# Four normalised spectral-mixing and MLP layers plus a top-k gated branch

A Trainium2 kernel in raw Bass, and a series of changes to it. Each change is traced through the code, then its result is given.

The kernel normalises x into `x_stream`, then computes a top-k gated branch for 16 tiles of 128 rows and keeps it in `acc`. Four layers of four turns follow, one turn per batch entry; three layers run in a `Fori` loop and the last is written out after it. In each turn TensorE does the transposes and matmuls into `ps_t`, `ps_qkv`, `ps_spec`, `ps_out` and `ps_fc`, ScalarE copies and applies table functions, VectorE does products and normalisation, GpSimd does differences, cross terms and inverse deviations, and SyncE moves the data. Each `slot` but the last two starts the front part of the turn two ahead while it finishes its own turn. Every order between engines comes from named semaphores with cumulative counts, which in the turns are mostly computed by `Turn.count` from layer and turn.

## The inputs

The reference program's inputs, by name, type and shape:

~~~text
L0_attn_x: float32 [4, 512, 128]
L0_attn_ln1_w: float32 [4, 128]
L0_attn_ln1_b: float32 [4, 128]
L0_attn_attn_w: float32 [4, 128, 384]
L0_attn_attn_b: float32 [4, 384]
L0_attn_aproj_w: float32 [4, 128, 128]
L0_attn_aproj_b: float32 [4, 128]
L0_attn_ln2_w: float32 [4, 128]
L0_attn_ln2_b: float32 [4, 128]
L0_attn_fc_w: float32 [4, 128, 512]
L0_attn_fc_b: float32 [4, 512]
L0_attn_mproj_w: float32 [4, 512, 128]
L0_attn_mproj_b: float32 [4, 128]
L0_ffn_weight: float32 [128, 128]
L0_ffn_bias: float32 [128]
L0_ffn_so_conv_w: float32 [32, 4]
L0_ffn_so_conv_b: float32 [32]
L0_ffn_so_gamma: float32 [32]
L0_ffn_so_beta: float32 [32]
L0_ffn_so_lin_w: float32 [128, 32]
L0_ffn_so_lin_b: float32 [128]
L0_ffn_si_conv_w: float32 [32, 4]
L0_ffn_si_conv_b: float32 [32]
L0_ffn_si_gamma: float32 [32]
L0_ffn_si_beta: float32 [32]
L0_ffn_si_lin_w: float32 [128, 32]
L0_ffn_si_lin_b: float32 [128]
~~~

## The kernel

This version passes the check below.

~~~python
from contextlib import ExitStack
import numpy as np
import concourse.bass as bass
from concourse import mybir
F32 = mybir.dt.float32
ALU = mybir.AluOpType
ACT = mybir.ActivationFunctionType
P = 128
B, S, E = 4, 512, 128
H, HD = 16, 8
LAYERS = 4
T = S // P
NT = B * T
FF = 4 * E
FK = FF // P
G = E // 4
TOPK = 32
EPS = 1e-5
TURN = 6.283185
INV_TURN = 1.0 / (2.0 * np.pi)
ROUND = 12582912.0
SELECTED = -3.0e38
NPAR = 11
LN1W, LN1B, QKVB, LN2W, LN2B, FCB = 0, 1, 2, 5, 6, 7
C_R, C_ID, C_GAIN, C_GROUP = 0, 128, 256, 768
NCONST = C_GROUP + G
def shape_constants():
    def cas(n):
        a = 2.0 * np.pi * np.outer(np.arange(n), np.arange(n)) / n
        return np.cos(a) + np.sin(a)
    c = np.zeros((P, NCONST), np.float64)
    c[:, C_R:C_R + E] = np.kron(cas(H), cas(HD)) / np.sqrt(E)
    c[:, C_ID:C_ID + P] = np.eye(P)
    kh = np.fft.fftfreq(H)[:, None, None]
    kd = np.fft.fftfreq(HD)[None, :, None]
    ks = np.fft.fftfreq(S)[None, None, :]
    km = np.sqrt(ks ** 2 + kh ** 2 + kd ** 2 + 1e-10)
    gain = np.cos(np.arctan(np.log(km + 1e-10))).reshape(E, S)
    lam = np.arange(S) / S
    t = np.arange(S) * 0.1
    mod = np.sin(t + lam) * np.cos(t - 2.0 * lam + 0.5 * lam ** 2)
    c[:, C_GAIN:C_GAIN + S] = gain * (1.0 + 0.1 * mod)
    c[:, C_GROUP:C_GROUP + G] = (np.arange(P)[:, None] // 4 == np.arange(G)[None, :])
    return c.astype(np.float32)
class Turn:
    def __init__(self, layer, k):
        self.layer = layer + k // B if isinstance(layer, int) or k >= B else layer
        self.base, self.k = layer, k
        self.b = k % B
        self.par = k % 2
        self.tiles = slice(T * self.b, T * self.b + T)
    def count(self, per=1, plus=0):
        return self.base * (B * per) + (self.k * per + plus)
    def pairs(self, per, plus=0):
        return self.base * (B // 2 * per) + (self.k // 2 * per + plus)
def build(nc, t, consts, out):
    with ExitStack() as ctx:
        def sb(name, shape, dt=F32):
            return ctx.enter_context(nc.sbuf_tensor(name, shape, dt))
        def psum(name, shape):
            return ctx.enter_context(nc.psum_tensor(name, shape, F32))
        def sem(name):
            return ctx.enter_context(nc.semaphore(name))
        const = sb("const", [P, NCONST])
        hartley = const[:, C_R:C_R + E]
        ident = const[:, C_ID:C_ID + P]
        gain = const[:, C_GAIN:C_GAIN + S]
        group = const[:, C_GROUP:C_GROUP + G]
        neg_hartley = sb("neg_hartley", [P, E])
        ones_row = sb("ones_row", [P, P])
        pause = sb("pause", [P, 1])
        eps_tile = sb("eps_tile", [P, T])
        minus_half = sb("minus_half", [P, NT])
        x_in = sb("x_in", [P, NT, E])
        x_stream = sb("x_stream", [P, NT, E])
        acc = sb("acc", [P, NT, E])
        par_rows = sb("par_rows", [LAYERS * NPAR, P])
        par_all = sb("par_all", [P, LAYERS * NPAR])
        par_pre = sb("par_pre", [P, LN2W])
        par_post = sb("par_post", [P, NPAR - LN2W])
        out_bias = sb("out_bias", [P, 2, LAYERS * E])
        w_qkv_raw = sb("w_qkv_raw", [P, 3 * E])
        w_qkv = sb("w_qkv", [P, 3, E])
        w_fc = sb("w_fc", [P, FF])
        w_mlp = sb("w_mlp", [P, LAYERS * FK * E])
        w_proj = sb("w_proj", [P, LAYERS * E])
        w_rproj = sb("w_rproj", [P, LAYERS * E])
        stats0 = sb("stats0", [P, NT, 6])
        stats1 = sb("stats1", [P, NT, 6])
        stats2 = sb("stats2", [P, NT, 6])
        meanvar0 = sb("meanvar0", [P, NT, 2])
        var_eps0 = sb("var_eps0", [P, NT])
        rstd0 = sb("rstd0", [P, NT])
        meanvar = sb("meanvar", [P, 2, NT, 2])
        var_eps = sb("var_eps", [P, 2, NT])
        rstd = sb("rstd", [P, 2, NT])
        normed = sb("normed", [P, 2, T, E])
        h1 = sb("h1", [P, S])
        h2 = sb("h2", [P, S])
        quat = sb("quat", [P, 2, 4, 3, S])
        turns = sb("turns", [P, 3, S])
        frac = sb("frac", [P, 3, S])
        square = sb("square", [P, 4, S])
        four_p = sb("four_p", [P, 4, S])
        triple = sb("triple", [P, 4, S])
        dprod = sb("dprod", [P, S])
        prod_a = sb("prod_a", [P, 2, S])
        prod_b = sb("prod_b", [P, 2, S])
        prod_c = sb("prod_c", [P, 2, S])
        cross_a = sb("cross_a", [P, 2, S])
        cross_b = sb("cross_b", [P, 2, S])
        filtered = sb("filtered", [P, S])
        hidden = sb("hidden", [P, FK, S])
        result = sb("result", [P, 2, T, E])
        xT = hidden
        conv_col = sb("conv_col", [P, 2])
        w_conv = sb("w_conv", [P, 2 * G])
        bott = sb("bott", [2 * G, 4])
        conv_out = triple[0:2 * G]
        gate = four_p[0:2 * G + 1]
        lin_rows = sb("lin_rows", [P, 2 * G])
        w_lin = sb("w_lin", [2 * G + 1, 2 * E])
        w_ffn = sb("w_ffn", [P, E])
        ffn_bias = sb("ffn_bias", [P, E])
        bn_stats = sb("bn_stats", [2 * G, B, 6])
        bn_mv = sb("bn_mv", [2 * G, 2])
        bn_sc = sb("bn_sc", [2 * G, 4])
        top = sb("top", [P, 2, 2, 8])
        logits = sb("logits", [P, 2, 2, E])
        left = sb("left", [P, 2, 2, E])
        neg_max = sb("neg_max", [P, 2, 2])
        expd = sb("expd", [P, 2, 2, E])
        esum = sb("esum", [P, 2, 2])
        rsum = sb("rsum", [P, 2, 2])
        kept = sb("kept", [P, 2, 2, E])
        branch = sb("branch", [P, 2, E])
        branch_x = sb("branch_x", [P, 2, E])
        sparse = sb("sparse", [P, 2, E])
        sparseT = sb("sparseT", [P, 2, E])
        ps_t = psum("ps_t", [P, S])
        ps_qkv = psum("ps_qkv", [P, 3, S])
        ps_spec = psum("ps_spec", [P, S])
        ps_out = psum("ps_out", [P, S])
        ps_fc = psum("ps_fc", [P, 2, S])
        s = {name: sem(name) for name in (
            "x0_in x1_in x2_in x3_in const_in par_in wproj_in wqkv_in wqkv_sb wfc_in wmlp_in obias_in conv_in lin_in "
            "bott_in ffnw_in linb_in out0_out out1_out rolled0 rolled1 "
            "const_made zeroed neg_made par_ps par_sb rproj_ps rproj_sb convw_made linT_ps linT_sb gate_ones "
            "s0_raw s0_mv s0_eps s0_rstd x0_ready xt_ps xt_sb conv_ps conv_sb bn_raw bn_mv_r bn_eps_r bn_rstd "
            "bn_scale_r bn_ms_r bn_shift gated logits_ps logits_sb full_ps topped negmax_r exped rsum_r kept_r branched "
            "sparsed branch_xed sparse_ps sparse_sb in_ps acc_made m8_r mr_r "
            "ln1_raw ln1_stats ln1_eps ln1_rstd ln1_norm t1_ps h1_sb qkv_ps qkv_sb diffed turned rounded fraced "
            "cosined par_pre_r par_post_r "
            "squared d_r u_r c0_r c1a_r zy_r zz_r c1_r pa_r pb_r pc_r c23_r crossa_r crossed tripled "
            "spec_ps filter_sb attn_ps x_mid ln2_raw ln2_stats ln2_eps ln2_rstd ln2_norm t2_ps h2_sb fc_ps "
            "gelued mlp_ps x_ready acc_mid resulted"
        ).split()}
        tiled = lambda ap: ap.rearrange("(b t p) e -> b p t e", t=T, p=P)
        x_dram = tiled(t["L0_attn_x"].rearrange("b s e -> (b s) e"))
        out_dram = tiled(out.rearrange("b s e -> (b s) e"))
        qkv_w_dram = t["L0_attn_attn_w"]
        fc_w_dram = t["L0_attn_fc_w"]
        block = ctx.enter_context(nc.Block())
        @block.sync
        def _(sp):
            for b in range(B):
                sp.dma_start(x_in[:, T * b:T * b + T, :], x_dram[b]).then_inc(s[f"x{b}_in"], 16)
                if b == 0:
                    sp.dma_start(const[:, :], consts).then_inc(s["const_in"], 16)
            for row, name in ((LN1W, "ln1_w"), (LN1B, "ln1_b"), (LN2W, "ln2_w"), (LN2B, "ln2_b")):
                sp.dma_start(par_rows[row:row + NPAR * (LAYERS - 1) + 1:NPAR, :],
                             t["L0_attn_" + name]).then_inc(s["par_in"], 16)
            for j in range(3):
                sp.dma_start(
                    par_rows[QKVB + j:QKVB + j + NPAR * (LAYERS - 1) + 1:NPAR, :].rearrange("l (h d) -> l h d", d=HD),
                    t["L0_attn_attn_b"].rearrange("l (h j d) -> j l h d", j=3, d=HD)[j]).then_inc(s["par_in"], 16)
            for k in range(FK):
                sp.dma_start(par_rows[FCB + k:FCB + k + NPAR * (LAYERS - 1) + 1:NPAR, :],
                             t["L0_attn_fc_b"][:, k * P:(k + 1) * P]).then_inc(s["par_in"], 16)
            sp.dma_start(w_qkv_raw[:, :], qkv_w_dram[0]).then_inc(s["wqkv_in"], 16)
            for g, name in enumerate(("so", "si")):
                sp.dma_start(conv_col[:, g:g + 1],
                             t[f"L0_ffn_{name}_conv_w"].rearrange("g (f o) -> (g f) o", o=1)).then_inc(s["conv_in"], 16)
                for c, vec in enumerate(("conv_b", "gamma", "beta")):
                    sp.dma_start(bott[g * G:(g + 1) * G, c:c + 1],
                                 t[f"L0_ffn_{name}_{vec}"].rearrange("(g o) -> g o", o=1)).then_inc(s["bott_in"], 16)
                sp.dma_start(lin_rows[:, g * G:(g + 1) * G], t[f"L0_ffn_{name}_lin_w"]).then_inc(s["lin_in"], 16)
            sp.dma_start(w_ffn[:, :], t["L0_ffn_weight"]).then_inc(s["ffnw_in"], 16)
            sp.wait_ge(s["gate_ones"], 1)
            sp.dma_start(ffn_bias[0:1, :], t["L0_ffn_bias"].rearrange("(o e) -> o e", o=1)).then_inc(s["ffnw_in"], 16)
            for g, name in enumerate(("so", "si")):
                sp.dma_start(w_lin[2 * G:2 * G + 1, g * E:(g + 1) * E],
                             t[f"L0_ffn_{name}_lin_b"].rearrange("(o e) -> o e", o=1)).then_inc(s["linb_in"], 16)
            sp.dma_start(w_proj[:, :].rearrange("p (l e) -> p l e", l=LAYERS),
                         t["L0_attn_aproj_w"].rearrange("l i e -> i l e")).then_inc(s["wproj_in"], 16)
            sp.dma_start(out_bias[0:1, 0, :], t["L0_attn_aproj_b"].rearrange("(o l) e -> o (l e)", o=1)).then_inc(s["obias_in"], 16)
            sp.dma_start(out_bias[0:1, 1, :], t["L0_attn_mproj_b"].rearrange("(o l) e -> o (l e)", o=1)).then_inc(s["obias_in"], 16)
            sp.dma_start(w_fc[:, :], fc_w_dram[0]).then_inc(s["wfc_in"], 16)
            sp.dma_start(w_mlp[:, :].rearrange("p (l k e) -> p l k e", l=LAYERS, k=FK),
                         t["L0_attn_mproj_w"].rearrange("l (k p) e -> p l k e", p=P)).then_inc(s["wmlp_in"], 16)
            def roll(n):
                q, r = quat[:, n.par, 0], quat[:, n.par, 2]
                sp.wait_ge(s["qkv_sb"], n.count(3, 3))
                done = s[f"rolled{n.par}"]
                sp.dma_start(r[HD:P], q[0:P - HD]).then_inc(done, 16)
                sp.dma_start(r[0:HD], q[P - HD:P]).then_inc(done, 16)
            roll(Turn(0, 0))
            roll(Turn(0, 1))
            def slot(m, more):
                n = Turn(m.base, m.k + 2)
                if n.k < B or more:
                    roll(n)
                if more and m.k == 1:
                    sp.wait_ge(s["wqkv_sb"], m.base + 1)
                    sp.dma_start(w_qkv_raw[:, :], qkv_w_dram[bass.ds(m.base + 1, 1)].rearrange("o p n -> p (o n)")).then_inc(s["wqkv_in"], 16)
                if more and m.k == B - 1:
                    sp.wait_ge(s["fc_ps"], m.base * (FK * B) + FK * B)
                    sp.dma_start(w_fc[:, :], fc_w_dram[bass.ds(m.base + 1, 1)].rearrange("o p n -> p (o n)")).then_inc(s["wfc_in"], 16)
            with sp.Fori(0, LAYERS - 1) as layer:
                for k in range(B):
                    slot(Turn(layer, k), True)
            for k in range(B):
                slot(Turn(LAYERS - 1, k), False)
            for b in range(B):
                sp.wait_ge(s["resulted"], b + 1)
                sp.dma_start(out_dram[b], result[:, b % 2]).then_inc(s[f"out{b % 2}_out"], 16)
            for par in range(2):
                sp.wait_ge(s[f"out{par}_out"], 32)
        @block.tensor
        def _(pe):
            def transposes(dst, src):
                for i in range(T):
                    last = pe.transpose(dst[:, i * P:(i + 1) * P], src[:, i], ident)
                return last
            pe.wait_ge(s["const_in"], 16)
            pe.wait_ge(s["par_in"], 11 * 16)
            pe.transpose(ps_spec[:, 0:LAYERS * NPAR], par_rows[:, :],
                         const[0:LAYERS * NPAR, C_ID:C_ID + LAYERS * NPAR]).then_inc(s["par_ps"], 1)
            pe.wait_ge(s["lin_in"], 32)
            pe.transpose(ps_out[0:2 * G, 0:P], lin_rows[:, :], ident).then_inc(s["linT_ps"], 1)
            for b in range(B):
                pe.wait_ge(s["x0_ready"], b + 1)
                if b:
                    pe.wait_ge(s["xt_sb"], b)
                transposes(ps_t, x_stream[:, T * b:T * b + T]).then_inc(s["xt_ps"], 1)
                pe.wait_ge(s["xt_sb"], b + 1)
                if b == 0:
                    pe.wait_ge(s["convw_made"], 1)
                if b >= 2:
                    pe.wait_ge(s["conv_sb"], b - 1)
                pe.matmul(ps_fc[0:2 * G, b % 2], w_conv[:, :], xT[:, b], start=True, stop=True).then_inc(s["conv_ps"], 1)
            def front(n):
                pe.wait_ge(s["ln1_norm"], n.count(1, 1))
                if isinstance(n.base, int) and n.base == 0 and n.k < 2:
                    pe.wait_ge(s["xt_sb"], B)
                if n.k:
                    pe.wait_ge(s["h1_sb"], n.count(1, 0))
                transposes(ps_t, normed[:, 0]).then_inc(s["t1_ps"], 1)
                pe.wait_ge(s["h1_sb"], n.count(1, 1))
                pe.wait_ge(s["wqkv_sb"], n.layer + 1)
                for j in range(3):
                    if n.k:
                        pe.wait_ge(s["qkv_sb"], n.count(3, j - 2))
                    pe.matmul(ps_qkv[:, j], w_qkv[:, j], h1[:, :], start=True, stop=True).then_inc(s["qkv_ps"], 1)
            front(Turn(0, 0))
            front(Turn(0, 1))
            pe.wait_ge(s["ffnw_in"], 32)
            pe.wait_ge(s["linT_sb"], 2)
            pe.wait_ge(s["linb_in"], 32)
            pe.wait_ge(s["gated"], 1)
            pe.wait_ge(s["gate_ones"], 1)
            pe.wait_ge(s["qkv_sb"], 6)
            def scores(i):
                b, c = i // T, (i % T) * P
                if i >= 2:
                    pe.wait_ge(s["logits_sb"], i - 1)
                    pe.wait_ge(s["branched"], i - 1)
                pe.matmul(ps_qkv[:, i % 2, 0:2 * E], gate[:, b, c:c + P], w_lin[:, :], start=True, stop=True).then_inc(s["logits_ps"], 1)
                pe.matmul(ps_fc[:, i % 2, 0:E], xT[:, b, c:c + P], w_ffn[:, :], start=True, stop=True).then_inc(s["full_ps"], 1)
            scores(0)
            for i in range(NT):
                if i + 1 < NT:
                    scores(i + 1)
                pe.wait_ge(s["sparsed"], i + 1)
                pe.wait_ge(s["sparse_sb"], i) if i else None
                pe.transpose(ps_t[:, 0:P], sparse[:, i % 2], ident).then_inc(s["sparse_ps"], 1)
                pe.wait_ge(s["sparse_sb"], i + 1)
                if i:
                    pe.wait_ge(s["acc_made"], i)
                pe.matmul(ps_out[:, 0:E], ones_row[:, :], ffn_bias[:, :], start=True, stop=False)
                pe.matmul(ps_out[:, 0:E], sparseT[:, i % 2], w_ffn[:, :], start=False, stop=True).then_inc(s["in_ps"], 1)
            pe.wait_ge(s["wproj_in"], 16)
            pe.matmul(ps_spec[:, :], hartley, w_proj[:, :], start=True, stop=True).then_inc(s["rproj_ps"], 1)
            pe.wait_ge(s["rproj_sb"], 1)
            pe.wait_ge(s["obias_in"], 32)
            pe.wait_ge(s["wmlp_in"], 16)
            pe.wait_ge(s["neg_made"], 1)
            pe.wait_ge(s["acc_made"], NT)
            def output(n, which, pieces, lhs):
                bias = out_bias[:, which, bass.ds(n.layer * E, E)]
                bias = bias.rearrange("p (o e) -> p o e", o=1).broadcast_to((P, T, E))
                pe.matmul(ps_out[:, :].rearrange("p (t e) -> p t e", t=T), ones_row[:, :], bias, start=True, stop=False,
                          skip_group_check=True)
                for i in range(T):
                    for k, w in enumerate(pieces):
                        last = pe.matmul(ps_out[:, i * E:(i + 1) * E], lhs(k, i), w, start=False,
                                         stop=(k == len(pieces) - 1), skip_group_check=True)
                return last
            def slot(m, more):
                pe.wait_ge(s["tripled"], m.count(1, 1))
                for j in range(4):
                    last = pe.matmul(ps_spec[:, :], neg_hartley[:, :] if j else hartley, triple[:, j],
                                     start=(j == 0), stop=(j == 3))
                last.then_inc(s["spec_ps"], 1)
                if m.k + 2 < B or more:
                    front(Turn(m.base, m.k + 2))
                pe.wait_ge(s["filter_sb"], m.count(1, 1))
                pe.wait_ge(s["x_ready"], m.count(1, B))
                output(m, 0, [w_rproj[:, bass.ds(m.layer * E, E)]],
                       lambda k, i: filtered[:, i * P:(i + 1) * P]).then_inc(s["attn_ps"], 1)
                pe.wait_ge(s["ln2_norm"], m.count(1, 1))
                pe.wait_ge(s["h1_sb"], m.count(1, 3) if (m.k + 2 < B or more) else LAYERS * B)
                transposes(ps_t, normed[:, 1]).then_inc(s["t2_ps"], 1)
                pe.wait_ge(s["h2_sb"], m.count(1, 1))
                pe.wait_ge(s["wfc_in"], m.layer * 16 + 16)
                for k in range(FK):
                    if k >= 2:
                        pe.wait_ge(s["gelued"], m.count(FK, k - 1))
                    pe.matmul(ps_fc[:, k % 2], w_fc[:, k * P:(k + 1) * P], h2[:, :], start=True, stop=True).then_inc(s["fc_ps"], 1)
                pe.wait_ge(s["gelued"], m.count(FK, FK))
                pe.wait_ge(s["x_mid"], m.count(1, 1))
                output(m, 1, [w_mlp[:, bass.ds(m.layer * (FK * E) + k * E, E)] for k in range(FK)],
                       lambda k, i: hidden[:, k, i * P:(i + 1) * P]).then_inc(s["mlp_ps"], 1)
            with pe.Fori(0, LAYERS - 1) as layer:
                for k in range(B):
                    slot(Turn(layer, k), True)
            for k in range(B):
                slot(Turn(LAYERS - 1, k), False)
        @block.scalar
        def _(act):
            act.wait_ge(s["par_ps"], 1)
            act.activation(par_all[:, :], ps_spec[:, 0:LAYERS * NPAR], ACT.Copy).then_inc(s["par_sb"], 1)
            act.wait_ge(s["gate_ones"], 1)
            act.wait_ge(s["linT_ps"], 1)
            for g in range(2):
                act.activation(w_lin[g * G:(g + 1) * G, g * E:(g + 1) * E], ps_out[g * G:(g + 1) * G, 0:P], ACT.Copy).then_inc(s["linT_sb"], 1)
            act.wait_ge(s["bott_in"], 6 * 16)
            for b in range(B):
                act.wait_ge(s["xt_ps"], b + 1)
                act.activation(xT[:, b], ps_t[:, :], ACT.Copy).then_inc(s["xt_sb"], 1)
                act.wait_ge(s["conv_ps"], b + 1)
                act.activation(conv_out[:, b], ps_fc[0:2 * G, b % 2], ACT.Identity, bias=bott[:, 0:1]).then_inc(s["conv_sb"], 1)
            def layer_vectors(dst, base, first, width, done):
                act.activation(dst[:, :], par_all[:, bass.ds(base * NPAR + first, width)], ACT.Copy).then_inc(done, 1)
            def front(n):
                if n.b == 0:
                    layer_vectors(par_pre, n.layer, 0, LN2W, s["par_pre_r"])
                    act.wait_ge(s["wqkv_in"], n.layer * 16 + 16)
                    if n.k:
                        act.wait_ge(s["qkv_ps"], n.count(3, 0))
                    act.activation(w_qkv[:, :].rearrange("p j (h d) -> p j h d", d=HD),
                                   w_qkv_raw[:, :].rearrange("p (h j d) -> p j h d", j=3, d=HD), ACT.Copy).then_inc(s["wqkv_sb"], 1)
                    act.wait_ge(s["par_pre_r"], n.layer + 1)
                act.wait_ge(s["t1_ps"], n.count(1, 1))
                if n.k:
                    act.wait_ge(s["qkv_ps"], n.count(3, 0))
                act.activation(h1[:, :], ps_t[:, :], ACT.Identity, bias=par_pre[:, LN1B:LN1B + 1],
                               scale=par_pre[:, LN1W:LN1W + 1]).then_inc(s["h1_sb"], 1)
                if n.k >= 2 or not isinstance(n.base, int):
                    act.wait_ge(s["tripled"], n.count(1, -1))
                    act.wait_ge(s["crossed"], n.count(1, -1))
                for j in range(3):
                    act.wait_ge(s["qkv_ps"], n.count(3, j + 1))
                    act.activation(quat[:, n.par, 0, j], ps_qkv[:, j], ACT.Identity,
                                   bias=par_pre[:, QKVB + j:QKVB + j + 1]).then_inc(s["qkv_sb"], 1)
                act.wait_ge(s["qkv_sb"], n.count(3, 3))
                if n.k:
                    act.wait_ge(s["fraced"], n.count(1, 0))
                    act.wait_ge(s["cosined"], n.count(1, 0))
                act.activation(turns[:, :], quat[:, n.par, 0], ACT.Identity, bias=0.25, scale=INV_TURN).then_inc(s["turned"], 1)
                act.wait_ge(s["turned"], n.count(1, 1))
                act.activation(frac[:, :], turns[:, :], ACT.Identity, bias=ROUND).then_inc(s["rounded"], 1)
                act.wait_ge(s["fraced"], n.count(1, 1))
                act.activation(quat[:, n.par, 3], frac[:, :], ACT.Sin, scale=-TURN).then_inc(s["cosined"], 1)
            act.wait_ge(s["par_sb"], 1)
            front(Turn(0, 0))
            front(Turn(0, 1))
            act.wait_ge(s["bn_shift"], 1)
            act.activation(gate[0:2 * G], conv_out[:, :], ACT.Gelu, bias=bn_sc[:, 3:4], scale=bn_sc[:, 1:2]).then_inc(s["gated"], 1)
            def logits_out(i):
                act.wait_ge(s["logits_ps"], i + 1)
                if i >= 2:
                    act.wait_ge(s["mr_r"], 8 * (i - 2) + 2)
                    act.wait_ge(s["exped"], 2 * (i - 1))
                act.activation(logits[:, i % 2], ps_qkv[:, i % 2, 0:2 * E], ACT.Copy).then_inc(s["logits_sb"], 1)
            logits_out(0)
            for i in range(NT):
                if i + 1 < NT:
                    logits_out(i + 1)
                act.wait_ge(s["negmax_r"], i + 1)
                act.wait_ge(s["logits_sb"], i + 1)
                if i >= 2:
                    act.wait_ge(s["kept_r"], 2 * (i - 1))
                    act.wait_ge(s["rsum_r"], i - 1)
                for g in range(2):
                    act.activation(expd[:, i % 2, g], logits[:, i % 2, g], ACT.Exp,
                                   bias=neg_max[:, i % 2, g:g + 1], accum_out=esum[:, i % 2, g:g + 1]).then_inc(s["exped"], 1)
                act.wait_ge(s["sparse_ps"], i + 1)
                if i >= 2:
                    act.wait_ge(s["in_ps"], i - 1)
                act.activation(sparseT[:, i % 2], ps_t[:, 0:P], ACT.Copy).then_inc(s["sparse_sb"], 1)
            act.wait_ge(s["rproj_ps"], 1)
            act.activation(w_rproj[:, :], ps_spec[:, :], ACT.Copy).then_inc(s["rproj_sb"], 1)
            def slot(m, more):
                if m.k + 2 < B or more:
                    front(Turn(m.base, m.k + 2))
                if m.b == 0:
                    layer_vectors(par_post, m.layer, LN2W, NPAR - LN2W, s["par_post_r"])
                    act.wait_ge(s["par_post_r"], m.layer + 1)
                act.wait_ge(s["t2_ps"], m.count(1, 1))
                act.activation(h2[:, :], ps_t[:, :], ACT.Identity, bias=par_post[:, LN2B - LN2W:LN2B - LN2W + 1],
                               scale=par_post[:, 0:1]).then_inc(s["h2_sb"], 1)
                if not (m.k + 2 < B or more):
                    act.wait_ge(s["mlp_ps"], m.count(1, 0))
                for k in range(FK):
                    act.wait_ge(s["fc_ps"], m.count(FK, k + 1))
                    f = FCB - LN2W + k
                    act.activation(hidden[:, k], ps_fc[:, k % 2], ACT.Gelu, bias=par_post[:, f:f + 1]).then_inc(s["gelued"], 1)
            with act.Fori(0, LAYERS - 1) as layer:
                for k in range(B):
                    slot(Turn(layer, k), True)
            for k in range(B):
                slot(Turn(LAYERS - 1, k), False)
        @block.vector
        def _(dve):
            tt, ts, stt = dve.tensor_tensor, dve.tensor_scalar, dve.scalar_tensor_tensor
            dve.memset(ones_row[:, :], 0.0)
            dve.memset(out_bias[:, :, :], 0.0)
            dve.memset(ffn_bias[:, :], 0.0).then_inc(s["zeroed"], 1)
            dve.wait_ge(s["zeroed"], 1)
            dve.memset(ones_row[0:1, :], 1.0)
            dve.memset(gate[2 * G:2 * G + 1, :, :], 1.0)
            dve.memset(quat[:, :, 1, :, 0:1], 0.0)
            dve.memset(dprod[:, 0:1], 0.0)
            dve.memset(w_lin[:, :], 0.0).then_inc(s["gate_ones"], 1)
            def layer_stats(n, which, raw, done, raw_count):
                stats = (stats1, stats2)[which][:, T * n.b:T * n.b + T]
                for i in range(T):
                    last = dve.bn_stats(stats[:, i], x_stream[:, T * n.b + i])
                last.then_inc(raw, 1)
                dve.wait_ge(raw, raw_count)
                dve.memset(pause[:, :], 0.0)
                for i in range(T):
                    last = dve.bn_aggr(meanvar[:, which, T * n.b + i], stats[:, i])
                last.then_inc(done, 1)
            def normalise(dst, src, b, mean, inverse):
                for i in range(T):
                    c = T * b + i
                    last = ts(dst[:, i], src[:, i], mean[:, c, 0:1], inverse[:, c:c + 1],
                              ALU.subtract, ALU.mult)
                return last
            for b in range(B):
                dve.wait_ge(s[f"x{b}_in"], 16)
                for i in range(T):
                    last = dve.bn_stats(stats0[:, T * b + i], x_in[:, T * b + i])
                last.then_inc(s["s0_raw"], 1)
                dve.wait_ge(s["s0_raw"], b + 1)
                for i in range(T):
                    last = dve.bn_aggr(meanvar0[:, T * b + i], stats0[:, T * b + i])
                last.then_inc(s["s0_mv"], 1)
            for b in range(B):
                dve.wait_ge(s["s0_rstd"], b + 1)
                normalise(x_stream[:, T * b:T * b + T], x_in[:, T * b:T * b + T], b, meanvar0, rstd0).then_inc(s["x0_ready"], 1)
            dve.wait_ge(s["conv_in"], 32)
            dve.wait_ge(s["const_in"], 16)
            for g in range(2):
                last = ts(w_conv[:, g * G:(g + 1) * G], group, conv_col[:, g:g + 1], None, ALU.mult)
            last.then_inc(s["convw_made"], 1)
            ts(neg_hartley[:, :], hartley, -1.0, None, ALU.mult).then_inc(s["neg_made"], 1)
            for b in range(B):
                dve.wait_ge(s["x0_ready"], b + 1)
                layer_stats(Turn(0, b), 0, s["ln1_raw"], s["ln1_stats"], b + 1)
            def front_norm(n):
                dve.wait_ge(s["ln1_rstd"], n.count(1, 1))
                if n.k:
                    dve.wait_ge(s["t1_ps"], n.count(1, 0))
                normalise(normed[:, 0], x_stream[:, n.tiles], n.b, meanvar[:, 0], rstd[:, 0]).then_inc(s["ln1_norm"], 1)
            def front_frac(n):
                dve.wait_ge(s["rounded"], n.count(1, 1))
                stt(frac[:, :], frac[:, :], ROUND, turns[:, :], ALU.subtract, ALU.subtract).then_inc(s["fraced"], 1)
            front_norm(Turn(0, 0))
            front_norm(Turn(0, 1))
            for b in range(B):
                dve.wait_ge(s["conv_sb"], b + 1)
                last = dve.bn_stats(bn_stats[:, b], conv_out[:, b])
            last.then_inc(s["bn_raw"], 1)
            dve.wait_ge(s["bn_raw"], 1)
            dve.bn_aggr(bn_mv[:, :], bn_stats[:, :]).then_inc(s["bn_mv_r"], 1)
            dve.wait_ge(s["bn_rstd"], 1)
            tt(bn_sc[:, 1:2], bott[:, 1:2], bn_sc[:, 0:1], ALU.mult).then_inc(s["bn_scale_r"], 1)
            dve.wait_ge(s["bn_scale_r"], 1)
            tt(bn_sc[:, 2:3], bn_mv[:, 0:1], bn_sc[:, 1:2], ALU.mult).then_inc(s["bn_ms_r"], 1)
            dve.wait_ge(s["bn_ms_r"], 1)
            tt(bn_sc[:, 3:4], bott[:, 2:3], bn_sc[:, 2:3], ALU.subtract).then_inc(s["bn_shift"], 1)
            front_frac(Turn(0, 0))
            front_frac(Turn(0, 1))
            m8 = [0]
            mr = [0]
            for i in range(NT):
                par = i % 2
                dve.wait_ge(s["logits_sb"], i + 1)
                for r in range(TOPK // 8):
                    for g in range(2):
                        src = left[:, par, g] if r else logits[:, par, g]
                        if r:
                            dve.wait_ge(s["mr_r"], 8 * i + 2 * (r - 1) + g + 1)
                        dve.max(top[:, par, g], src).then_inc(s["m8_r"], 1)
                    if r == 0:
                        dve.wait_ge(s["m8_r"], 8 * i + 2)
                        if i >= 2:
                            dve.wait_ge(s["exped"], 2 * (i - 1))
                        ts(neg_max[:, par, :], top[:, par, :, 0], -1.0, None, ALU.mult).then_inc(s["negmax_r"], 1)
                    for g in range(2):
                        src = left[:, par, g] if r else logits[:, par, g]
                        dve.wait_ge(s["m8_r"], 8 * i + 2 * r + g + 1)
                        dve.match_replace(left[:, par, g], top[:, par, g], src, SELECTED).then_inc(s["mr_r"], 1)
                dve.wait_ge(s["exped"], 2 * i + 2)
                dve.reciprocal(rsum[:, par, :], esum[:, par, :]).then_inc(s["rsum_r"], 1)
                for g in range(2):
                    dve.wait_ge(s["mr_r"], 8 * i + 7 + g)
                    stt(kept[:, par, g], left[:, par, g], SELECTED, expd[:, par, g], ALU.is_equal, ALU.mult).then_inc(s["kept_r"], 1)
                dve.wait_ge(s["rsum_r"], i + 1)
                dve.wait_ge(s["kept_r"], 2 * i + 1)
                dve.wait_ge(s["full_ps"], i + 1)
                if i >= 2:
                    dve.wait_ge(s["branch_xed"], i - 1)
                    dve.wait_ge(s["sparse_ps"], i - 1)
                stt(branch[:, par], kept[:, par, 0], rsum[:, par, 0:1], ps_fc[:, par, 0:E], ALU.mult, ALU.mult).then_inc(s["branched"], 1)
                dve.wait_ge(s["kept_r"], 2 * i + 2)
                stt(sparse[:, par], kept[:, par, 1], rsum[:, par, 1:2], x_stream[:, i], ALU.mult, ALU.mult).then_inc(s["sparsed"], 1)
                if i:
                    dve.wait_ge(s["in_ps"], i)
                    dve.wait_ge(s["branch_xed"], i)
                    tt(acc[:, i - 1], ps_out[:, 0:E], branch_x[:, 1 - par], ALU.add).then_inc(s["acc_made"], 1)
            dve.wait_ge(s["in_ps"], NT)
            dve.wait_ge(s["branch_xed"], NT)
            tt(acc[:, NT - 1], ps_out[:, 0:E], branch_x[:, (NT - 1) % 2], ALU.add).then_inc(s["acc_made"], 1)
            def comps(n, j):
                return quat[:, n.par, :, j]
            def products_1(n):
                a, b = comps(n, 0), comps(n, 1)
                dve.wait_ge(s["diffed"], n.count(1, 1))
                dve.wait_ge(s["cosined"], n.count(1, 1))
                dve.wait_ge(s[f"rolled{n.par}"], n.pairs(32, 32))
                tt(square[:, :], a, b, ALU.mult).then_inc(s["squared"], 1)
                tt(prod_a[:, :], a[:, 0:1].broadcast_to((P, 2, S)), b[:, 2:4], ALU.mult).then_inc(s["pa_r"], 1)
                tt(prod_b[:, :], a[:, 2:4], b[:, 0:1].broadcast_to((P, 2, S)), ALU.mult).then_inc(s["pb_r"], 1)
            def products_2(n):
                a, b = comps(n, 0), comps(n, 1)
                one = n.count(1, 1)
                dve.wait_ge(s["squared"], one)
                tt(dprod[:, 1:S], square[:, 0, 1:S], square[:, 0, 0:S - 1], ALU.subtract).then_inc(s["d_r"], 1)
                tt(prod_c[:, 0], square[:, 0], square[:, 1], ALU.subtract)
                tt(prod_c[:, 1], square[:, 2], square[:, 3], ALU.add).then_inc(s["u_r"], 1)
                dve.wait_ge(s["d_r"], one)
                tt(four_p[:, 1], dprod[:, :], square[:, 1], ALU.add).then_inc(s["c1a_r"], 1)
                dve.wait_ge(s["u_r"], one)
                tt(four_p[:, 0], prod_c[:, 0], prod_c[:, 1], ALU.subtract).then_inc(s["c0_r"], 1)
                dve.wait_ge(s["pb_r"], one)
                tt(prod_a[:, :], prod_a[:, :], prod_b[:, :], ALU.add).then_inc(s["pc_r"], 1)
            def products_3(n):
                a, b = comps(n, 0), comps(n, 1)
                one = n.count(1, 1)
                dve.wait_ge(s["c0_r"], one)
                tt(prod_c[:, 0], a[:, 2], b[:, 3], ALU.mult)
                tt(prod_c[:, 1], a[:, 3], b[:, 2], ALU.mult).then_inc(s["zy_r"], 1)
                dve.wait_ge(s["crossed"], one)
                dve.wait_ge(s["pc_r"], one)
                tt(four_p[:, 2], prod_a[:, 0], cross_b[:, 1], ALU.add)
                tt(four_p[:, 3], prod_a[:, 1], cross_b[:, 0], ALU.subtract).then_inc(s["c23_r"], 1)
                dve.wait_ge(s["zy_r"], one)
                tt(prod_c[:, 0], prod_c[:, 0], prod_c[:, 1], ALU.subtract).then_inc(s["zz_r"], 1)
                dve.wait_ge(s["zz_r"], one)
                dve.wait_ge(s["c1a_r"], one)
                tt(four_p[:, 1], four_p[:, 1], prod_c[:, 0], ALU.add).then_inc(s["c1_r"], 1)
            def products_4(n):
                dve.wait_ge(s["c1_r"], n.count(1, 1))
                dve.wait_ge(s["c23_r"], n.count(1, 1))
                if n.k:
                    dve.wait_ge(s["spec_ps"], n.count(1, 0))
                tt(triple[:, :], four_p[:, :], comps(n, 2), ALU.mult).then_inc(s["tripled"], 1)
            products_1(Turn(0, 0))
            products_2(Turn(0, 0))
            products_3(Turn(0, 0))
            products_4(Turn(0, 0))
            def tiles3(ap):
                return ap.rearrange("p (t e) -> p t e", t=T)
            def slot(m, more):
                has_next = m.k + 1 < B or more
                has_front = m.k + 2 < B or more
                n = Turn(m.base, m.k + 1)
                f = Turn(m.base, m.k + 2)
                if has_front:
                    front_norm(f)
                if has_next:
                    products_1(n)
                dve.wait_ge(s["spec_ps"], m.count(1, 1))
                tt(filtered[:, :], ps_spec[:, :], gain, ALU.mult).then_inc(s["filter_sb"], 1)
                if has_next:
                    products_2(n)
                dve.wait_ge(s["attn_ps"], m.count(1, 1))
                x = x_stream[:, m.tiles]
                tt(x, tiles3(ps_out[:, :]), x, ALU.add).then_inc(s["x_mid"], 1)
                dve.wait_ge(s["x_mid"], m.count(1, 1))
                layer_stats(m, 1, s["ln2_raw"], s["ln2_stats"], m.count(1, 1))
                if has_front:
                    front_frac(f)
                dve.wait_ge(s["ln2_rstd"], m.count(1, 1))
                normalise(normed[:, 1], x, m.b, meanvar[:, 1], rstd[:, 1]).then_inc(s["ln2_norm"], 1)
                if has_next:
                    products_3(n)
                    products_4(n)
                dve.wait_ge(s["mlp_ps"], m.count(1, 1))
                if more:
                    tt(x, tiles3(ps_out[:, :]), x, ALU.add).then_inc(s["x_ready"], 1)
                    dve.wait_ge(s["x_ready"], m.count(1, 1 + B))
                    layer_stats(m, 0, s["ln1_raw"], s["ln1_stats"], m.count(1, 1 + B))
                else:
                    dve.wait_ge(s["acc_mid"], m.b + 1)
                    if m.b >= 2:
                        dve.wait_ge(s[f"out{m.b % 2}_out"], 16)
                    tt(result[:, m.b % 2], tiles3(ps_out[:, :]), acc[:, m.tiles], ALU.add).then_inc(s["resulted"], 1)
                    if m.b < B - 1:
                        dve.sem_inc(s["x_ready"], 1)
            for _ in range(B):
                dve.sem_inc(s["x_ready"], 1)
            with dve.Fori(0, LAYERS - 1) as layer:
                for k in range(B):
                    slot(Turn(layer, k), True)
            for k in range(B):
                slot(Turn(LAYERS - 1, k), False)
        @block.gpsimd
        def _(pool):
            tt, ts = pool.tensor_tensor, pool.tensor_scalar
            pool.memset(eps_tile[:, :], EPS)
            pool.memset(minus_half[:, :], -0.5).then_inc(s["const_made"], 1)
            pool.wait_ge(s["const_made"], 1)
            def inverse_std(b, mv, ve, rs, ready, ready_count, eps_done, eps_count, done):
                c = slice(T * b, T * b + T)
                pool.wait_ge(ready, ready_count)
                tt(ve[:, c], mv[:, c, 1], eps_tile[:, :], ALU.add).then_inc(eps_done, 1)
                pool.wait_ge(eps_done, eps_count)
                tt(rs[:, c], ve[:, c], minus_half[:, c], ALU.pow).then_inc(done, 1)
            def rstd_front(n):
                inverse_std(n.b, meanvar[:, 0], var_eps[:, 0], rstd[:, 0], s["ln1_stats"], n.count(1, 1), s["ln1_eps"], n.count(1, 1), s["ln1_rstd"])
            def rstd_back(n):
                inverse_std(n.b, meanvar[:, 1], var_eps[:, 1], rstd[:, 1], s["ln2_stats"], n.count(1, 1), s["ln2_eps"], n.count(1, 1), s["ln2_rstd"])
            for b in range(B):
                inverse_std(b, meanvar0, var_eps0, rstd0, s["s0_mv"], b + 1, s["s0_eps"], b + 1, s["s0_rstd"])
            for b in range(B):
                rstd_front(Turn(0, b))
            def diff(n):
                x, d = quat[:, n.par, 0], quat[:, n.par, 1]
                pool.wait_ge(s["qkv_sb"], n.count(3, 3))
                tt(d[:, :, 1:S], x[:, :, 1:S], x[:, :, 0:S - 1], ALU.subtract).then_inc(s["diffed"], 1)
            pool.wait_ge(s["bn_mv_r"], 1)
            ts(bn_sc[:, 2:3], bn_mv[:, 1:2], EPS, 1.0, ALU.add, ALU.mult).then_inc(s["bn_eps_r"], 1)
            pool.wait_ge(s["bn_eps_r"], 1)
            tt(bn_sc[:, 0:1], bn_sc[:, 2:3], minus_half[0:2 * G, 0:1], ALU.pow).then_inc(s["bn_rstd"], 1)
            diff(Turn(0, 0))
            diff(Turn(0, 1))
            for i in range(NT):
                pool.wait_ge(s["branched"], i + 1)
                if i >= 2:
                    pool.wait_ge(s["acc_made"], i - 1)
                tt(branch_x[:, i % 2], branch[:, i % 2], x_in[:, i], ALU.add).then_inc(s["branch_xed"], 1)
            def cross(n):
                a, b = quat[:, n.par, :, 0], quat[:, n.par, :, 1]
                pool.wait_ge(s["diffed"], n.count(1, 1))
                pool.wait_ge(s["cosined"], n.count(1, 1))
                pool.wait_ge(s[f"rolled{n.par}"], n.pairs(32, 32))
                if n.k:
                    pool.wait_ge(s["c23_r"], n.count(1, 0))
                tt(cross_a[:, :], a[:, 1:2].broadcast_to((P, 2, S)), b[:, 2:4], ALU.mult)
                tt(cross_b[:, :], a[:, 2:4], b[:, 1:2].broadcast_to((P, 2, S)), ALU.mult).then_inc(s["crossa_r"], 1)
                pool.wait_ge(s["crossa_r"], n.count(1, 1))
                tt(cross_b[:, :], cross_b[:, :], cross_a[:, :], ALU.subtract).then_inc(s["crossed"], 1)
            cross(Turn(0, 0))
            def slot(m, more):
                if m.k + 1 < B or more:
                    cross(Turn(m.base, m.k + 1))
                rstd_back(m)
                if m.k + 2 < B or more:
                    diff(Turn(m.base, m.k + 2))
                if more:
                    rstd_front(Turn(m.base, m.k + B))
                else:
                    pool.wait_ge(s["x_mid"], m.count(1, 1))
                    tt(acc[:, m.tiles], acc[:, m.tiles], x_stream[:, m.tiles], ALU.add).then_inc(s["acc_mid"], 1)
            with pool.Fori(0, LAYERS - 1) as layer:
                for k in range(B):
                    slot(Turn(layer, k), True)
            for k in range(B):
                slot(Turn(LAYERS - 1, k), False)
_INS = (["L0_attn_" + n for n in ("x", "ln1_w", "ln1_b", "attn_w", "attn_b", "aproj_w", "aproj_b", "ln2_w", "ln2_b",
                                  "fc_w", "fc_b", "mproj_w", "mproj_b")]
        + ["L0_ffn_weight", "L0_ffn_bias"]
        + [f"L0_ffn_{g}_{n}" for g in ("so", "si") for n in ("conv_w", "conv_b", "gamma", "beta", "lin_w", "lin_b")])
def kernel(**inputs):
    import numpy as _np
    import concourse.bacc as _bacc
    from concourse import mybir as _mybir
    from concourse.bass_utils import run_bass_kernel_spmd as _run
    nc = _bacc.Bacc("TRN2", target_bir_lowering=False, num_devices=1)
    arrays, aps = {}, {}
    for name in _INS:
        a = _np.ascontiguousarray(inputs[name])
        arrays[f"in_{name}_dram"] = a
        aps[name] = nc.dram_tensor(f"in_{name}_dram", a.shape, _mybir.dt.from_np(a.dtype), kind="ExternalInput").ap()
    c = shape_constants()
    arrays["shape_constants_dram"] = c
    consts = nc.dram_tensor("shape_constants_dram", c.shape, _mybir.dt.float32, kind="ExternalInput").ap()
    out = nc.dram_tensor("out_0_dram", (B, S, E), _mybir.dt.float32, kind="ExternalOutput").ap()
    build(nc, aps, consts, out)
    r = _run(nc, [arrays], core_ids=[0])
    return r.results[0]["out_0_dram"]
~~~

## The check

Each version is built for the chip and then run in the instruction-level simulator with its race detector on. The run must end, and the outputs must be finite and agree with the reference within bounds. A version can fail by a data race (a PSUM bank conflict among them), a semaphore race, a deadlock, NaN or inf, wrong values, a read of memory that it has not written, or a refusal by the build. The simulator fills memory that was never written with NaN and refuses most reads of bytes that still belong to an earlier tile.

## Change 1, to the kernel above

~~~diff
--- before.py
+++ after.py
@@ -253,6 +253,8 @@
                 pe.wait_ge(s["ln1_norm"], n.count(1, 1))
                 if isinstance(n.base, int) and n.base == 0 and n.k < 2:
                     pe.wait_ge(s["xt_sb"], B)
+                else:
+                    pe.wait_ge(s["h2_sb"], n.count(1, -2))
                 if n.k:
                     pe.wait_ge(s["h1_sb"], n.count(1, 0))
                 transposes(ps_t, normed[:, 0]).then_inc(s["t1_ps"], 1)
@@ -308,6 +310,8 @@
                 return last
             def slot(m, more):
                 pe.wait_ge(s["tripled"], m.count(1, 1))
+                if m.k or not isinstance(m.base, int):
+                    pe.wait_ge(s["filter_sb"], m.count(1, 0))
                 for j in range(4):
                     last = pe.matmul(ps_spec[:, :], neg_hartley[:, :] if j else hartley, triple[:, j],
                                      start=(j == 0), stop=(j == 3))
@@ -418,9 +422,11 @@
                     layer_vectors(par_post, m.layer, LN2W, NPAR - LN2W, s["par_post_r"])
                     act.wait_ge(s["par_post_r"], m.layer + 1)
                 act.wait_ge(s["t2_ps"], m.count(1, 1))
+                if m.k or not isinstance(m.base, int):
+                    act.wait_ge(s["fc_ps"], m.count(FK, 0))
                 act.activation(h2[:, :], ps_t[:, :], ACT.Identity, bias=par_post[:, LN2B - LN2W:LN2B - LN2W + 1],
                                scale=par_post[:, 0:1]).then_inc(s["h2_sb"], 1)
-                if not (m.k + 2 < B or more):
+                if m.k or not isinstance(m.base, int):
                     act.wait_ge(s["mlp_ps"], m.count(1, 0))
                 for k in range(FK):
                     act.wait_ge(s["fc_ps"], m.count(FK, k + 1))
@@ -605,6 +611,8 @@
                 if has_next:
                     products_1(n)
                 dve.wait_ge(s["spec_ps"], m.count(1, 1))
+                if m.k or not isinstance(m.base, int):
+                    dve.wait_ge(s["attn_ps"], m.count(1, 0))
                 tt(filtered[:, :], ps_spec[:, :], gain, ALU.mult).then_inc(s["filter_sb"], 1)
                 if has_next:
                     products_2(n)
~~~

The change adds waits on `h2_sb`, `filter_sb`, `fc_ps` and `attn_ps` before `ps_t`, `ps_spec`, `h2` and `filtered` are rewritten, and widens the `mlp_ps` wait before `hidden`. Two things are to be checked: whether the `h2_sb` count awaited in `front` is reached without needing that same `front`, and whether ScalarE's `mlp_ps` wait names a turn whose output matmuls need nothing queued behind it.

Number the turns t = 4 × layer + `m.k`. TensorE's slot t calls `front` for turn t + 2, so `n.count(1, -2)` equals t. ScalarE raises `h2_sb` once per turn, so the count t needs the `h2` writes of turns 0 to t - 1. TensorE's slot t - 1 has already passed `pe.wait_ge(s["h2_sb"], m.count(1, 1))` at the same t, ahead of its fc matmuls, and turn 0 asks for 0. The wait needs nothing from its own `front`.

In ScalarE's slot t, `mlp_ps` is awaited at t, which names turn t - 1. Those output matmuls wait for `gelued` at 4t and `x_mid` at t. ScalarE issued the four `Gelu` calls in its slot t - 1, and VectorE's `x_mid` follows turn t - 1's `attn_ps`. ScalarE's `t2_ps` wait at t + 1, ahead of the `mlp_ps` wait, already needs `ln2_norm` at t + 1, which VectorE raises after passing `mlp_ps` at t in its slot t - 1, so no circle forms.

The remaining counts are met too. `filter_sb` at t was awaited in TensorE's slot t - 1, `attn_ps` at t in VectorE's slot t - 1, and `fc_ps` at 4t covers turn t - 1's four matmuls.

Verdict: it passes the check.

Result: the version passed the check.

## Change 2, to the kernel above

~~~diff
--- before.py
+++ after.py
@@ -508,10 +508,10 @@
             mr = [0]
             for i in range(NT):
                 par = i % 2
-                dve.wait_ge(s["logits_sb"], i + 1)
+                dve.wait_ge(s["logits_ps"], i + 1)
                 for r in range(TOPK // 8):
                     for g in range(2):
-                        src = left[:, par, g] if r else logits[:, par, g]
+                        src = left[:, par, g] if r else ps_qkv[:, par, g * E:(g + 1) * E]
                         if r:
                             dve.wait_ge(s["mr_r"], 8 * i + 2 * (r - 1) + g + 1)
                         dve.max(top[:, par, g], src).then_inc(s["m8_r"], 1)
~~~

The change makes VectorE's first-round `dve.max` read the scores from `ps_qkv` after `logits_ps`, while the first-round `match_replace` still reads `logits`. Two things are to be checked: whether `scores` rewrites a slice of `ps_qkv` only after `dve.max` has read it, and whether every first-round `match_replace`, the first tile's included, is ordered after the ScalarE copy that fills `logits`.

`scores(i)` rewrites slice `i % 2`, last used by tile i - 2, once `branched` reaches i - 1. Before VectorE raises `branched` for that tile it passes `dve.wait_ge(s["m8_r"], 8 * i + 2)`, which needs both first-round `dve.max` calls. TensorE's rewrite is therefore ordered after those reads.

The wait directly before first-round `match_replace` is for `m8_r`, which `dve.max` itself raises. At tile 0 VectorE has awaited `logits_ps` at 1 but not `logits_sb`, so `match_replace` can read `logits` before ScalarE's copy fills it.

An earlier pair is also unordered. `logits_out(0)` and both `dve.max` calls of tile 0 start on the same `logits_ps` count of 1. Both engines read `ps_qkv[:, 0]`, whose 512 fp32 columns are 2,048 bytes, one bank. The Trainium skill's PSUM page says that two engines on one bank and quadrant collide, reads included, even at disjoint columns, and that the data read can be wrong. This race is met first, because `match_replace` stands behind both `dve.max` calls.

Verdict: it fails with a data race.

Result: the version failed with a data race.

~~~text
PsumBankConflict: PSUM bank conflict (core 0): Activation READ(ps_qkv) and the earlier DVE READ(ps_qkv) both use PSUM bank 1, partitions 0-31, and nothing orders them: the earlier instruction is DVE instruction #115 and engine Activation is only synchronized with DVE instructions through #113. Two engines may not access one 2048-byte PSUM bank within the same 32-partition quadrant at the same time, reads included and whether or not their bytes overlap (here partitions 0-127 on DVE and 0-127 on Activation): the bank is one single-ported RAM per partition and the hardware does not arbitrate. On trn2 the NEFF runs to completion and NRT reports TRAINIUM_NC_ERROR_TYPE_PSUM_COLLISION (NRT_EXEC_COMPLETED_WITH_ERR, code 1004), a colliding read can return corrupted data and a colliding Activation or DVE write is mostly dropped; measured for every pairing of a PE write, an Activation read or write and a DVE read or write in one block, clean across quadrants and across banks. Order the two with a semaphore wait, or put them on different banks. (neuron-cc's scheduler fences such pairs, in a pass concourse does not run; Tile serializes the accesses to each PSUM bank.)
[cut]
~~~

## Change 3, on top of change 1

~~~diff
--- before.py
+++ after.py
@@ -126,7 +126,6 @@
         bn_mv = sb("bn_mv", [2 * G, 2])
         bn_sc = sb("bn_sc", [2 * G, 4])
         top = sb("top", [P, 2, 2, 8])
-        logits = sb("logits", [P, 2, 2, E])
         left = sb("left", [P, 2, 2, E])
         neg_max = sb("neg_max", [P, 2, 2])
         expd = sb("expd", [P, 2, 2, E])
@@ -147,7 +146,7 @@
             "bott_in ffnw_in linb_in out0_out out1_out rolled0 rolled1 "
             "const_made zeroed neg_made par_ps par_sb rproj_ps rproj_sb convw_made linT_ps linT_sb gate_ones "
             "s0_raw s0_mv s0_eps s0_rstd x0_ready xt_ps xt_sb conv_ps conv_sb bn_raw bn_mv_r bn_eps_r bn_rstd "
-            "bn_scale_r bn_ms_r bn_shift gated logits_ps logits_sb full_ps topped negmax_r exped rsum_r kept_r branched "
+            "bn_scale_r bn_ms_r bn_shift gated logits_ps full_ps topped negmax_r exped rsum_r kept_r branched "
             "sparsed branch_xed sparse_ps sparse_sb in_ps acc_made m8_r mr_r "
             "ln1_raw ln1_stats ln1_eps ln1_rstd ln1_norm t1_ps h1_sb qkv_ps qkv_sb diffed turned rounded fraced "
             "cosined par_pre_r par_post_r "
@@ -275,7 +274,8 @@
             def scores(i):
                 b, c = i // T, (i % T) * P
                 if i >= 2:
-                    pe.wait_ge(s["logits_sb"], i - 1)
+                    pe.wait_ge(s["exped"], 2 * (i - 1))
+                    pe.wait_ge(s["mr_r"], 8 * (i - 1))
                     pe.wait_ge(s["branched"], i - 1)
                 pe.matmul(ps_qkv[:, i % 2, 0:2 * E], gate[:, b, c:c + P], w_lin[:, :], start=True, stop=True).then_inc(s["logits_ps"], 1)
                 pe.matmul(ps_fc[:, i % 2, 0:E], xT[:, b, c:c + P], w_ffn[:, :], start=True, stop=True).then_inc(s["full_ps"], 1)
@@ -391,23 +391,14 @@
             front(Turn(0, 1))
             act.wait_ge(s["bn_shift"], 1)
             act.activation(gate[0:2 * G], conv_out[:, :], ACT.Gelu, bias=bn_sc[:, 3:4], scale=bn_sc[:, 1:2]).then_inc(s["gated"], 1)
-            def logits_out(i):
+            for i in range(NT):
+                act.wait_ge(s["negmax_r"], i + 1)
                 act.wait_ge(s["logits_ps"], i + 1)
-                if i >= 2:
-                    act.wait_ge(s["mr_r"], 8 * (i - 2) + 2)
-                    act.wait_ge(s["exped"], 2 * (i - 1))
-                act.activation(logits[:, i % 2], ps_qkv[:, i % 2, 0:2 * E], ACT.Copy).then_inc(s["logits_sb"], 1)
-            logits_out(0)
-            for i in range(NT):
-                if i + 1 < NT:
-                    logits_out(i + 1)
-                act.wait_ge(s["negmax_r"], i + 1)
-                act.wait_ge(s["logits_sb"], i + 1)
                 if i >= 2:
                     act.wait_ge(s["kept_r"], 2 * (i - 1))
                     act.wait_ge(s["rsum_r"], i - 1)
                 for g in range(2):
-                    act.activation(expd[:, i % 2, g], logits[:, i % 2, g], ACT.Exp,
+                    act.activation(expd[:, i % 2, g], ps_qkv[:, i % 2, g * E:(g + 1) * E], ACT.Exp,
                                    bias=neg_max[:, i % 2, g:g + 1], accum_out=esum[:, i % 2, g:g + 1]).then_inc(s["exped"], 1)
                 act.wait_ge(s["sparse_ps"], i + 1)
                 if i >= 2:
@@ -514,10 +505,10 @@
             mr = [0]
             for i in range(NT):
                 par = i % 2
-                dve.wait_ge(s["logits_sb"], i + 1)
+                dve.wait_ge(s["logits_ps"], i + 1)
                 for r in range(TOPK // 8):
                     for g in range(2):
-                        src = left[:, par, g] if r else logits[:, par, g]
+                        src = left[:, par, g] if r else ps_qkv[:, par, g * E:(g + 1) * E]
                         if r:
                             dve.wait_ge(s["mr_r"], 8 * i + 2 * (r - 1) + g + 1)
                         dve.max(top[:, par, g], src).then_inc(s["m8_r"], 1)
@@ -527,7 +518,7 @@
                             dve.wait_ge(s["exped"], 2 * (i - 1))
                         ts(neg_max[:, par, :], top[:, par, :, 0], -1.0, None, ALU.mult).then_inc(s["negmax_r"], 1)
                     for g in range(2):
-                        src = left[:, par, g] if r else logits[:, par, g]
+                        src = left[:, par, g] if r else ps_qkv[:, par, g * E:(g + 1) * E]
                         dve.wait_ge(s["m8_r"], 8 * i + 2 * r + g + 1)
                         dve.match_replace(left[:, par, g], top[:, par, g], src, SELECTED).then_inc(s["mr_r"], 1)
                 dve.wait_ge(s["exped"], 2 * i + 2)
@@ -624,6 +615,8 @@
                 if has_front:
                     front_frac(f)
                 dve.wait_ge(s["ln2_rstd"], m.count(1, 1))
+                if m.k or not isinstance(m.base, int):
+                    dve.wait_ge(s["t2_ps"], m.count(1, 0))
                 normalise(normed[:, 1], x, m.b, meanvar[:, 1], rstd[:, 1]).then_inc(s["ln2_norm"], 1)
                 if has_next:
                     products_3(n)
~~~

The change drops `logits` and `logits_sb`, lets VectorE and ScalarE read the scores from `ps_qkv`, and adds a `t2_ps` wait before `normed[:, 1]` is rewritten. Two things are to be checked: whether the `Exp` activations and first-round `match_replace` calls never access one `ps_qkv` bank at once, and whether the waits in `scores` cover both engines' reads before a bank is rewritten.

For tile 0, `neg_max` is computed after `m8_r` reaches 2, so both `dve.max` reads of `ps_qkv` are finished when `negmax_r` becomes 1. That count releases ScalarE's `Exp`, whose `logits_ps` wait at 1 is already met. Directly behind `neg_max` on VectorE stand two first-round `match_replace` calls, which wait for `m8_r` at 1 and 2, both reached.

`Exp` and `match_replace` now both read `ps_qkv[:, 0]`. Its 512 fp32 columns are 2,048 bytes, one bank, on all 128 partitions. `Exp` does not wait for `mr_r`, and these `match_replace` calls do not wait for `exped`, so the engines can read the bank together. The Trainium skill's PSUM page counts two engines' reads of one bank and quadrant as a collision that returns wrong data.

In `scores(i)`, `exped` at 2(i - 1) covers both `Exp` calls of tile i - 2, and `mr_r` at 8(i - 1) covers its eight `match_replace` calls. The rewrite is ordered, but the two reads within each tile are left racing.

Verdict: it fails with a data race.

Result: the version failed with a data race.

~~~text
PsumBankConflict: PSUM bank conflict (core 0): Activation READ(ps_qkv) and the earlier DVE READ(ps_qkv) both use PSUM bank 1, partitions 0-31, and nothing orders them: the earlier instruction is DVE instruction #118 and engine Activation is only synchronized with DVE instructions through #116. Two engines may not access one 2048-byte PSUM bank within the same 32-partition quadrant at the same time, reads included and whether or not their bytes overlap (here partitions 0-127 on DVE and 0-127 on Activation): the bank is one single-ported RAM per partition and the hardware does not arbitrate. On trn2 the NEFF runs to completion and NRT reports TRAINIUM_NC_ERROR_TYPE_PSUM_COLLISION (NRT_EXEC_COMPLETED_WITH_ERR, code 1004), a colliding read can return corrupted data and a colliding Activation or DVE write is mostly dropped; measured for every pairing of a PE write, an Activation read or write and a DVE read or write in one block, clean across quadrants and across banks. Order the two with a semaphore wait, or put them on different banks. (neuron-cc's scheduler fences such pairs, in a pass concourse does not run; Tile serializes the accesses to each PSUM bank.)
[cut]
~~~

## Change 4, to the kernel above

~~~diff
--- before.py
+++ after.py
@@ -253,6 +253,8 @@
                 pe.wait_ge(s["ln1_norm"], n.count(1, 1))
                 if isinstance(n.base, int) and n.base == 0 and n.k < 2:
                     pe.wait_ge(s["xt_sb"], B)
+                else:
+                    pe.wait_ge(s["h2_sb"], n.count(1, -2))
                 if n.k:
                     pe.wait_ge(s["h1_sb"], n.count(1, 0))
                 transposes(ps_t, normed[:, 0]).then_inc(s["t1_ps"], 1)
@@ -273,7 +275,8 @@
             def scores(i):
                 b, c = i // T, (i % T) * P
                 if i >= 2:
-                    pe.wait_ge(s["logits_sb"], i - 1)
+                    pe.wait_ge(s["exped"], 2 * (i - 1))
+                    pe.wait_ge(s["mr_r"], 8 * (i - 1))
                     pe.wait_ge(s["branched"], i - 1)
                 pe.matmul(ps_qkv[:, i % 2, 0:2 * E], gate[:, b, c:c + P], w_lin[:, :], start=True, stop=True).then_inc(s["logits_ps"], 1)
                 pe.matmul(ps_fc[:, i % 2, 0:E], xT[:, b, c:c + P], w_ffn[:, :], start=True, stop=True).then_inc(s["full_ps"], 1)
~~~

The change adds an `h2_sb` wait to later calls of `front` and replaces the `logits_sb` wait in `scores` with waits on `exped` and `mr_r`. Two things are to be checked: whether the `exped` count implies that the ScalarE copy out of the `ps_qkv` slice being rewritten has finished, and whether the new counts are reached without work that TensorE issues only after `scores` or `front`.

ScalarE's two `Exp` calls for tile i - 2 stand behind `act.wait_ge(s["logits_sb"], i + 1)`, which for that tile asks for i - 1 copies. Each tile adds two to `exped`, so 2 * (i - 1) needs both of those calls, and with them the copies of tiles 0 to i - 2. The copy of tile i - 2 is the last reader of slice `i % 2`, since VectorE reads `logits`. The rewrite in `scores` is ordered after it.

TensorE calls `scores(i)` after its loop has passed `sparsed` at i - 1. VectorE raises that count for tile i - 2 behind `exped` at 2(i - 2) + 2, which is 2(i - 1), and behind `mr_r` at 8(i - 2) + 8, which is 8(i - 1). Both new counts are already reached; `scores(2)` asks for 2 and 8 after `sparsed` is 1.

In `front`, called from the slot of turn t, `n.count(1, -2)` equals t. TensorE's slot t - 1 awaited `h2_sb` at t before its fc matmuls, and turn 0 asks for 0. No wait needs later TensorE work.

Verdict: it passes the check.

Result: the version passed the check.

## Change 5, on top of change 1

~~~diff
--- before.py
+++ after.py
@@ -253,8 +253,6 @@
                 pe.wait_ge(s["ln1_norm"], n.count(1, 1))
                 if isinstance(n.base, int) and n.base == 0 and n.k < 2:
                     pe.wait_ge(s["xt_sb"], B)
-                else:
-                    pe.wait_ge(s["h2_sb"], n.count(1, -2))
                 if n.k:
                     pe.wait_ge(s["h1_sb"], n.count(1, 0))
                 transposes(ps_t, normed[:, 0]).then_inc(s["t1_ps"], 1)
@@ -624,6 +622,8 @@
                 if has_front:
                     front_frac(f)
                 dve.wait_ge(s["ln2_rstd"], m.count(1, 1))
+                if m.k or not isinstance(m.base, int):
+                    dve.wait_ge(s["t2_ps"], m.count(1, 0))
                 normalise(normed[:, 1], x, m.b, meanvar[:, 1], rstd[:, 1]).then_inc(s["ln2_norm"], 1)
                 if has_next:
                     products_3(n)
~~~

The change removes the `h2_sb` wait from `front` and adds a `t2_ps` wait before VectorE rewrites `normed[:, 1]`. Two things are to be checked: whether TensorE's other waits order each `front` transpose into `ps_t` after ScalarE's read of `ps_t` into `h2`, and whether the `t2_ps` count covers the previous turn's transposes and is reached without the `normalise` it guards.

Number the turns t = 4 × layer + `m.k`. ScalarE's read of `ps_t` into `h2` for turn t - 1 raises `h2_sb` to t. TensorE's slot t - 1 contains `pe.wait_ge(s["h2_sb"], m.count(1, 1))`, which is t, before its fc matmuls. The `front` for turn t + 2 comes later, in slot t, and the removed count `n.count(1, -2)` was the same t. For turn 0 the last `ps_t` reader is ScalarE's `sparseT` copy, and TensorE awaited `sparse_sb` at 16. Each `front` transpose is ordered after that read.

`t2_ps` rises once per turn, so `m.count(1, 0)` = t covers turn t - 1's transposes, the readers of `normed[:, 1]`. They wait for `ln2_norm` at t, which is turn t - 1's `normalise`; the guarded one raises it to t + 1. VectorE's slot t - 1 also passed `mlp_ps` at t, and that follows those transposes through `h2_sb`, `fc_ps` and `gelued`. At turn 12, where the condition skips the new wait, this `mlp_ps` wait at 12 gives the order.

Verdict: it passes the check.

Result: the version passed the check.
